# A change to a kernel

A Trainium2 kernel in raw Bass. Each change is traced through the code before it is run; then its result is given, and at the end why.

## The inputs

From the reference program:

~~~python
kernel_name = 'mk_metaformer_d1_conv_nchw256_r2_0886f8'
~~~

The reference program's inputs, by name, type and shape:

~~~text
x: float32 [16, 128, 32, 32]
L0_conv_w_qkv: float32 [768, 128]
L0_conv_w_out: float32 [128, 256]
L0_conv_b_out: float32 [128]
L0_ffn_Wr: float32 [128, 8]
L0_ffn_br: float32 [8]
L0_ffn_W1: float32 [8, 128, 128]
L0_ffn_b1: float32 [8, 128]
L0_ffn_g1: float32 [8, 128]
L0_ffn_be1: float32 [8, 128]
L0_ffn_m1: float32 [8, 128]
L0_ffn_v1: float32 [8, 128]
L0_ffn_W2: float32 [8, 128, 128]
L0_ffn_b2: float32 [8, 128]
L0_ffn_g2: float32 [8, 128]
L0_ffn_be2: float32 [8, 128]
L0_ffn_m2: float32 [8, 128]
L0_ffn_v2: float32 [8, 128]
L0_ffn_Wo: float32 [8, 128, 128]
L0_ffn_bo: float32 [8, 128]
~~~

## The kernel

This version passes the check below. Parts that the changes do not touch are left out, as marked.

~~~python
from contextlib import ExitStack
import numpy as np
import concourse.bass as bass
from concourse import mybir
F32 = mybir.dt.float32
F32R = mybir.dt.float32r
ALU = mybir.AluOpType
ACT = mybir.ActivationFunctionType
AX = mybir.AxisListType
IMAGES, C, SIDE = 16, 128, 32
PIXELS = SIDE * SIDE
CHUNKS = PIXELS // 128
HEADS, HEAD_DIM = 8, 32
LATENT = HEADS * HEAD_DIM
EXPERTS, HIDDEN = 8, 128
# ... lines 16 to 28 stand in the diff
        def keep(name, shape, dt=F32):
            return whole.enter_context(nc.sbuf_tensor(name, shape, dt))
        psum = whole.enter_context(nc.psum_tensor("psum", [128, 8, BANK], F32))
        def banks(first, n):
            return psum[:, first:first + n, :].rearrange("p b n -> p (b n)")
        w_hi = keep("w_hi", [128, 3, EXPERTS, 128], F32R)
        w_lo = keep("w_lo", [128, 3, EXPERTS, 128], F32R)
        ident = keep("ident", [128, 128])
        t2 = keep("t2", [HIDDEN, EXPERTS])
        bo_sb = keep("bo_sb", [EXPERTS, C])
        wr_sb = keep("wr_sb", [C, EXPERTS])
# ... lines 40 to 50 stand in the diff
            return ctx.enter_context(nc.sbuf_tensor(name, shape, dt))
# ... lines 52 to 58 stand in the diff
        wkT_hi = sb("wkT_hi", [C, LATENT], F32R)
        wkT_lo = sb("wkT_lo", [C, LATENT], F32R)
# ... lines 61 to 73 stand in the diff
        xn_hi = [sb(f"xn_hi{p}", [C, PIXELS], F32R) for p in range(2)]
        xn_lo = [sb(f"xn_lo{p}", [C, PIXELS], F32R) for p in range(2)]
        ek = [sb(f"ek{j}", [128, PIXELS]) for j in range(2)]
        ekT = [sb(f"ekT{j}", [128, CHUNKS, 128]) for j in range(2)]
# ... lines 78 to 84 left out
        mT_hi = sb("mT_hi", [C, C], F32R)
        mT_lo = sb("mT_lo", [C, C], F32R)
        xn2T = sb("xn2T", [128, CHUNKS, C])
        xn2 = [sb(f"xn2_{p}", [C, PIXELS]) for p in range(2)]
        st = [sb(f"st{k}", [128, CHUNKS, 6]) for k in range(2)]
        ln = [sb(f"ln{k}", [128, 8, CHUNKS]) for k in range(2)]
        p_tok, p_chan, p_k, p_e, p_g = banks(0, 2), banks(2, 2), banks(4, 2), banks(6, 1), banks(7, 1)
        attn_w = sem("attn_w")
        expert_w = sem("expert_w")
        in_loaded = [sem(f"in_loaded{p}") for p in range(2)]
        res_loaded = [sem(f"res_loaded{p}") for p in range(2)]
        x1_stored = [sem(f"x1_stored{p}") for p in range(2)]
# ... lines 97 to 123 stand in the diff
        def _(sp):
            sp.dma_start(ident[:], ident_in).then_inc(attn_w, 16)
            sp.dma_start(x_in[0][:], x[0]).then_inc(in_loaded[0], 16)
            sp.dma_start(wqkv_sb[:], w_qkv.rearrange("(t p) c -> p t c", p=128)).then_inc(attn_w, 16)
            sp.dma_start(wout_sb[:], w_out).then_inc(attn_w, 16)
            sp.dma_start(heads[:], heads_in).then_inc(attn_w, 16)
# ... lines 130 to 146 stand in the diff
                    if not isinstance(t, int) or t >= 2:
                        sp.wait_ge(x1t_done, t - 1)
# ... lines 149 to 156 stand in the diff
            rounds(sp, step)
            for p in range(2):
                sp.wait_ge(x1_stored[p], 16 * (IMAGES // 2))
                sp.wait_ge(xn2_stored[p], 16 * (IMAGES // 2))
        @block.tensor
        def _(pe):
            pe.wait_ge(attn_w, 5 * 16)
            for k in range(4):
                pe.transpose(p_tok[:, 128 * k:128 * (k + 1)], wqkv_sb[:, 2 + k, :], ident[:])
# ... lines 166 to 175 stand in the diff
                        half = slice(128 * j, 128 * (j + 1))
# ... lines 177 to 213 stand in the diff
                    turn_e(t, 0, 0)
                    turn_e(t, 0, 1)
                    add_g(t, p, 0, 0)
                    add_g(t, p, 0, 1)
# ... lines 218 to 238 stand in the diff
                    pe.wait_ge(xn_lo_done, t + 1)
                wait(pe, exp_done, 2 * t + j)
                for w, xs in ((wkT_hi, xn_hi), (wkT_lo, xn_hi), (wkT_hi, xn_lo)):
                    for n in range(2):
                        cols = slice(BANK * n, BANK * (n + 1))
                        mm = pe.matmul(p_k[:, cols], w[:, half], xs[p][:, cols],
                                       start=w is wkT_hi and xs is xn_hi, stop=xs is xn_lo, skip_group_check=True)
                mm.then_inc(k_done, 1)
# ... lines 247 to 264 stand in the diff
                                   start=chunk == 0, stop=chunk == CHUNKS - 1)
# ... lines 266 to 326 stand in the diff
                if j == 0:
                    wait(act, rsum_done, t - 1)
                nc.scalar.activation(ek[j][:], p_k, ACT.Exp, bias=negmax[:, j:j + 1],
                                     accum_out=sums[p][:, j:j + 1]).then_inc(exp_done, 1)
            rounds(act, step)
            act.wait_ge(scaled, 2)
            for k in (2, 1, 0):
                if k == 0:
                    act.wait_ge(w1_shifted, 1)
                nc.scalar.copy(w_hi[:, k].rearrange("p e h -> p (e h)"),
                               w_raw[:, k].rearrange("p e h -> p (e h)")).then_inc(w_hi_done, 1)
        @block.vector
        def _(dve):
            dve.wait_ge(wk_hi_done, 1)
# ... lines 341 to 360 stand in the diff
                    dve.wait_ge(y_done, t)
                    wait(dve, m_done, t - 1)
# ... lines 363 to 395 stand in the diff
                nc.vector.tensor_reduce(rawmax[:, j:j + 1], p_k, AX.X, ALU.max).then_inc(max_done, 1)
                dve.wait_ge(max_done, 2 * t + j + 1)
                nc.vector.tensor_scalar(negmax[:, j:j + 1], rawmax[:, j:j + 1], -1.0, None, ALU.mult).then_inc(negmax_done, 1)
            rounds(dve, step)
# ... lines 400 to 407 stand in the diff
            for n, k in enumerate((2, 1, 0)):
                dve.wait_ge(w_hi_done, n + 1)
                if k == 0:
                    dve.wait_ge(w1_shifted, 1)
                nc.vector.tensor_tensor(w_lo[:, k].rearrange("p e h -> p (e h)"), flat[k],
# ... lines 413 to 439 stand in the diff
                def then(ins):
                    nonlocal n
                    n += 1
                    ins.then_inc(ln_step, 1)
                def ready(count):
                    pool.wait_ge(ln_step, base + count)
                then(nc.gpsimd.tensor_tensor(o[:, 0], s[:, :, 1], s[:, :, 4], ALU.add))
# ... lines 447 to 455 left out
                then(nc.gpsimd.tensor_tensor(o[:, 3], o[:, 5], const[:, eps], ALU.add))
                ready(7)
                then(nc.gpsimd.tensor_tensor(o[:, 4], o[:, 3], const[:, MINUS_HALF], ALU.pow))
                ready(8)
                then(nc.gpsimd.tensor_tensor(o[:, 6], o[:, 4], const[:, ROOT_C], ALU.mult))
                ready(9)
                then(nc.gpsimd.tensor_tensor(o[:, 5], o[:, 0], o[:, 6], ALU.mult))
# ... lines 463 to 481 stand in the diff
    L2_LAG, L3_LAG = 1, 3
    with ExitStack() as ctx:
        def sb(name, shape, dt=F32):
            return ctx.enter_context(nc.sbuf_tensor(name, shape, dt))
        def sem(name):
            return ctx.enter_context(nc.semaphore(name))
        featT = sb("featT", [C, PIXELS])
# ... lines 489 to 497 left out
        bias_out = sb("bias_out", [C, PIXELS])
        xn2 = [sb(f"b_xn2_{p}", [C, PIXELS]) for p in range(2)]
        x1 = [sb(f"b_x1_{p}", [C, PIXELS]) for p in range(2)]
        xs_hi = [sb(f"xs_hi{p}", [C, PIXELS], F32R) for p in range(2)]
        xs_lo = [sb(f"xs_lo{p}", [C, PIXELS], F32R) for p in range(2)]
# ... lines 503 to 505 left out
        h2w = [sb(f"h2w_{p}", [HIDDEN, PIXELS]) for p in range(2)]
        h2_hi = [sb(f"h2_hi{p}", [HIDDEN, PIXELS], F32R) for p in range(2)]
        h2_lo = [sb(f"h2_lo{p}", [HIDDEN, PIXELS], F32R) for p in range(2)]
        z1, z2, y = [banks(0, 2), banks(2, 2)], banks(4, 2), banks(6, 2)
        xn2_loaded = [sem(f"xn2_loaded{p}") for p in range(2)]
        x1_loaded = [sem(f"x1_loaded{p}") for p in range(2)]
        out_stored = [sem(f"out_stored{p}") for p in range(2)]
        turned, feat_moved, logits_done, step_done = sem("turned"), sem("feat_moved"), sem("logits_done"), sem("step_done")
        grown_done, route_done, routeT_done, routeT_moved = sem("grown_done"), sem("route_done"), sem("routeT_done"), sem("routeT_moved")
        spread, spread_moved_act, spread_moved_dve = sem("spread"), sem("spread_moved_act"), sem("spread_moved_dve")
        bias_done, bias_moved = sem("bias_done"), sem("bias_moved")
        l1_done, l2_done, l3_done = sem("l1_done"), sem("l2_done"), sem("l3_done")
        h1_hi_done, h1_lo_done, h2_done = sem("h1_hi_done"), sem("h1_lo_done"), sem("h2_done")
        h2w_done, h2_hi_done, h2_lo_done = sem("h2w_done"), sem("h2_hi_done"), sem("h2_lo_done")
        xs_hi_done, xs_lo_done, x1_biased, out_done = sem("xs_hi_done"), sem("xs_lo_done"), sem("x1_biased"), sem("out_done")
# ... lines 521 to 531 left out
        def exists(s):
            return not isinstance(s, int) or 0 <= s < SLOTS
# ... lines 534 to 557 left out
        def _(pe):
            for n in range(CHUNKS):
                mm = pe.transpose(y[:, 128 * n:128 * (n + 1)], feat[:, n, :], ident[:])
            mm.then_inc(turned, 1)
            pe.wait_ge(feat_moved, 1)
            for n in range(CHUNKS):
                mm = pe.matmul(z2[:, EXPERTS * n:EXPERTS * (n + 1)], featT[:, 128 * n:128 * (n + 1)], wr_sb[:], start=True, stop=True)
            mm.then_inc(logits_done, 1)
            pe.wait_ge(route_done, 1)
            for n in range(CHUNKS):
                mm = pe.transpose(y[0:EXPERTS, 128 * n:128 * (n + 1)], route[:, n, :], ident[:])
            mm.then_inc(routeT_done, 1)
            for e in range(EXPERTS):
                if e >= 2:
                    pe.wait_ge((spread_moved_act, spread_moved_dve)[e % 2], e // 2)
                for n in range(CHUNKS):
                    mm = pe.transpose(z1[e % 2][:, 128 * n:128 * (n + 1)],
# ... lines 575 to 577 left out
            for n in range(2):
                mm = pe.matmul(z2[:, BANK * n:BANK * (n + 1)], bo_sb[:], routeT[:, BANK * n:BANK * (n + 1)], start=True, stop=True)
# ... lines 580 to 583 left out
            def layer(dst, which, e, hi, lo, first, last):
                for w, part in ((w_hi, hi), (w_lo, hi), (w_hi, lo)):
                    for n in range(2):
                        cols = slice(BANK * n, BANK * (n + 1))
                        mm = pe.matmul(dst[:, cols], w[:, which, e, :], part[:, cols],
                                       start=first and w is w_hi and part is hi, stop=last and part is lo, skip_group_check=True)
                return mm
            def slot(s, k, image):
                if exists(s):
                    e, p = k % EXPERTS, k // EXPERTS
                    if e == 0:
                        pe.wait_ge(xs_lo_done, image + 1)
                    wait(pe, h1_lo_done, s - 1)
                    layer(z1[k % 2], 0, e, xs_hi[p], xs_lo[p], True, True).then_inc(l1_done, 1)
                if exists(s - L2_LAG):
                    pe.wait_ge(h1_lo_done, s - L2_LAG + 1)
                    wait(pe, h2_done, s - L2_LAG)
                    r = (k - L2_LAG) % 2
                    layer(z2, 1, (k - L2_LAG) % EXPERTS, h1_hi[r], h1_lo[r], True, True).then_inc(l2_done, 1)
                if exists(s - L3_LAG):
                    e = (k - L3_LAG) % EXPERTS
                    pe.wait_ge(h2_lo_done, s - L3_LAG + 1)
                    if e == 0:
                        wait(pe, out_done, image)
                    r = (k - L3_LAG) % 2
                    layer(y, 2, e, h2_hi[r], h2_lo[r], e == 0, e == EXPERTS - 1).then_inc(l3_done, 1)
            slots(pe, slot)
        @block.scalar
        def _(act):
            act.wait_ge(turned, 1)
            nc.scalar.mul(featT[:], y, 1.0 / IMAGES).then_inc(feat_moved, 1)
            act.wait_ge(xn2_loaded[0], 16)
            nc.scalar.copy(xs_hi[0][:], xn2[0][:]).then_inc(xs_hi_done, 1)
# ... lines 617 to 619 left out
            nc.scalar.copy(routeT[:], y[0:EXPERTS, :]).then_inc(routeT_moved, 1)
            for e in range(0, EXPERTS, 2):
                act.wait_ge(spread, e + 1)
                nc.scalar.copy(route_all[:, e, :], z1[0]).then_inc(spread_moved_act, 1)
# ... lines 624 to 634 stand in the diff
                    wait(act, l2_done, s - 1)
                    nc.scalar.activation(h1_hi[r][:], z1[r], ACT.Relu).then_inc(h1_hi_done, 1)
                if exists(s - 1):
                    r, e = (k - 1) % 2, (k - 1) % EXPERTS
# ... lines 639 to 648 stand in the diff
        def _(dve):
            dve.wait_ge(xs_hi_done, 1)
            nc.vector.tensor_tensor(xs_lo[0][:], xn2[0][:], xs_hi[0][:].bitcast(F32), ALU.subtract).then_inc(xs_lo_done, 1)
            dve.wait_ge(logits_done, 1)
            nc.vector.tensor_tensor(logits[:], z2[:, 0:CHUNKS * EXPERTS].rearrange("p (n e) -> p n e", e=EXPERTS),
                                    br_sb[:].unsqueeze(1).to_broadcast([128, CHUNKS, EXPERTS]), ALU.add).then_inc(step_done, 1)
# ... lines 655 to 657 left out
            nc.vector.tensor_tensor(shifted[:], logits[:], top[:].unsqueeze(2).to_broadcast([128, CHUNKS, EXPERTS]),
                                    ALU.subtract).then_inc(step_done, 1)
            dve.wait_ge(grown_done, 1)
            nc.vector.tensor_reduce(total[:], grown[:], AX.X, ALU.add).then_inc(step_done, 1)
# ... lines 662 to 664 left out
            nc.vector.tensor_tensor(route[:], grown[:], share[:].unsqueeze(2).to_broadcast([128, CHUNKS, EXPERTS]),
                                    ALU.mult).then_inc(route_done, 1)
            for e in range(1, EXPERTS, 2):
                dve.wait_ge(spread, e + 1)
# ... lines 669 to 678 stand in the diff
                    nc.vector.scalar_tensor_tensor(out=h1_lo[r][:], in0=z1[r], scalar=0.0, in1=h1_hi[r][:].bitcast(F32),
                                                   op0=ALU.max, op1=ALU.subtract).then_inc(h1_lo_done, 1)
                if exists(s - 1):
                    r, e = (k - 1) % 2, (k - 1) % EXPERTS
                    dve.wait_ge(h2_done, s)
# ... lines 684 to 693 stand in the diff
                    dve.wait_ge(x1_biased, image)
                    nc.vector.tensor_tensor(x1[p][:], y, x1[p][:], ALU.add).then_inc(out_done, 1)
            slots(dve, slot)
# ... lines 697 to 706 stand in the diff
    import concourse.bacc as bacc
# ... lines 708 to 714 stand in the diff
        "w_out": np.asarray(L0_conv_w_out),
        "b_out": np.asarray(L0_conv_b_out).reshape(C, 1),
        "Wr": np.asarray(L0_ffn_Wr),
        "br": np.ascontiguousarray(np.broadcast_to(np.asarray(L0_ffn_br)[None, :], (128, EXPERTS))),
        "W1": np.asarray(L0_ffn_W1),
        "W2": np.asarray(L0_ffn_W2),
        "Wo": np.asarray(L0_ffn_Wo),
        "small": np.ascontiguousarray(small),
# ... lines 723 to 729 stand in the diff
    args = [nc.dram_tensor(name, a.shape, F32, kind="ExternalInput").ap() for name, a in arrays.items()]
    out = nc.dram_tensor("out_0", [IMAGES, C, PIXELS], F32, kind="ExternalOutput").ap()
    metaformer_kernel(nc, *args, out)
    result = run(nc, [arrays], core_ids=[0]).results[0]["out_0"]
    return result.reshape(IMAGES, C, SIDE, SIDE)
~~~

## The check

Each version is built for the chip and then run in the instruction-level simulator with its race detector on. The run must end, and the outputs must be finite and agree with the reference within bounds. A version can fail by a data race, a semaphore race, a deadlock, NaN or inf, wrong values, a read of memory that it has not written, or a refusal by the build. The simulator fills memory that was never written with NaN and refuses most reads of bytes that still belong to an earlier tile.

## Change 1, to the kernel above

~~~diff
--- before.py
+++ after.py
@@ -16,13 +16,14 @@
 BANK = 512
 LN_C_EPS, LN_T_EPS, BN_EPS = 1e-6, 1e-5, 1e-3
 G1, V1, B1, M1, BE1, G2, V2, B2, M2, BE2 = range(10)
-S1, T1, S2, T2 = range(4)
-QUARTER_C, ROOT_C, MINUS_HALF, LN_C_EPS_C, LN_T_EPS_C = range(5)
-CONSTANTS = {QUARTER_C: C / 4, ROOT_C: C ** 0.5, MINUS_HALF: -0.5, LN_C_EPS_C: C * LN_C_EPS, LN_T_EPS_C: C * LN_T_EPS}
+S1, T1, S2 = range(3)
+QUARTER_C, ROOT_C, MINUS_HALF, LN_C_EPS_C, LN_T_EPS_C, BN_EPS_K, ONE_C = range(7)
+CONSTANTS = {QUARTER_C: C / 4, ROOT_C: C ** 0.5, MINUS_HALF: -0.5, LN_C_EPS_C: C * LN_C_EPS, LN_T_EPS_C: C * LN_T_EPS,
+             BN_EPS_K: BN_EPS, ONE_C: 1.0 / C}
 def wait(engine, semaphore, count):
     if not isinstance(count, int) or count > 0:
         engine.wait_ge(semaphore, count)
-def metaformer_kernel(nc, x, w_qkv, w_out, b_out, Wr, br, W1, W2, Wo, small, bo, ident_in, heads_in, sel_in, out):
+def metaformer_kernel(nc, x, w_qkv, w_out, b_out, Wr, br, W1, W2, Wo, small, bo, ident_in, heads_in, out):
     x1_dram = nc.dram_tensor("x1_scratch", [IMAGES, C, PIXELS], F32, kind="Internal").ap()
     xn2_dram = nc.dram_tensor("xn2_scratch", [IMAGES, C, PIXELS], F32, kind="Internal").ap()
     with ExitStack() as whole:
@@ -40,11 +41,11 @@
         br_sb = keep("br_sb", [128, EXPERTS])
         feat = keep("feat", [128, CHUNKS, C])
         attention_block(nc, psum, banks, x, w_qkv, w_out, b_out, Wr, br, W1, W2, Wo, small, bo,
-                        ident_in, heads_in, sel_in, x1_dram, xn2_dram,
+                        ident_in, heads_in, x1_dram, xn2_dram,
                         w_hi, w_lo, ident, t2, bo_sb, wr_sb, br_sb, feat)
         expert_block(nc, banks, x1_dram, xn2_dram, w_hi, w_lo, ident, t2, bo_sb, wr_sb, br_sb, feat, out)
 def attention_block(nc, psum, banks, x, w_qkv, w_out, b_out, Wr, br, W1, W2, Wo, small, bo,
-                    ident_in, heads_in, sel_in, x1_dram, xn2_dram,
+                    ident_in, heads_in, x1_dram, xn2_dram,
                     w_hi, w_lo, ident, t2, bo_sb, wr_sb, br_sb, feat):
     with ExitStack() as ctx:
         def sb(name, shape, dt=F32):
@@ -52,7 +53,6 @@
         def sem(name):
             return ctx.enter_context(nc.semaphore(name))
         heads = sb("heads", [128, 128])
-        sel = sb("sel", [EXPERTS, EXPERTS, 128])
         wqkv_sb = sb("wqkv_sb", [128, 6, C])
         wout_sb = sb("wout_sb", [C, LATENT])
         bout_sb = sb("bout_sb", [C, 1])
@@ -61,13 +61,15 @@
         wvT = sb("wvT", [C, LATENT])
         woutT = sb("woutT", [128, 2, C])
         w_raw = sb("w_raw", [128, 3, EXPERTS, 128])
-        small_sb = sb("small_sb", [EXPERTS, 10, HIDDEN])
-        bn_std = sb("bn_std", [EXPERTS, 2, HIDDEN])
-        bn_tmp = sb("bn_tmp", [EXPERTS, 2, HIDDEN])
-        rows = sb("rows", [EXPERTS, 4, HIDDEN])
+        small_sb = sb("small_sb", [HIDDEN, 10, EXPERTS])
+        bn_std = sb("bn_std", [HIDDEN, 2, EXPERTS])
+        bn_tmp = sb("bn_tmp", [HIDDEN, 2, EXPERTS])
+        cols = sb("cols", [HIDDEN, 3, EXPERTS])
         minus_mean = sb("minus_mean", [128, 128])
+        xT = sb("xT", [128, CHUNKS, C])
+        x1T = sb("x1T", [128, CHUNKS, C])
+        ln_wait = sb("ln_wait", [128, CHUNKS])
         const = sb("const", [128, len(CONSTANTS), CHUNKS])
-        half_neg = sb("half_neg", [128, HIDDEN])
         x_in = [sb(f"x_in{p}", [C, PIXELS]) for p in range(2)]
         x_res = [sb(f"x_res{p}", [C, PIXELS]) for p in range(2)]
         xnT = [sb(f"xnT{p}", [128, CHUNKS, C]) for p in range(2)]
@@ -97,27 +99,29 @@
         xn2_stored = [sem(f"xn2_stored{p}") for p in range(2)]
         const_set = sem("const_set")
         wT_done, wk_hi_done, wT_moved = sem("wT_done"), sem("wk_hi_done"), sem("wT_moved")
-        bn_step, rows_done, bcast_done, scaled = sem("bn_step"), sem("rows_done"), sem("bcast_done"), sem("scaled")
+        bn_step, cols_done, bcast_done, scaled = sem("bn_step"), sem("cols_done"), sem("bcast_done"), sem("scaled")
         shift_done, w1_shifted, w_hi_done, w_split = sem("shift_done"), sem("w1_shifted"), sem("w_hi_done"), sem("w_split")
         k_done, ctx_done, tx_done, y_done = sem("k_done"), sem("ctx_done"), sem("tx_done"), sem("y_done")
         m_done, mx_done, e_done, g_done = sem("m_done"), sem("mx_done"), sem("e_done"), sem("g_done")
         xnt_done, x1t_done, xn2t_done = sem("xnt_done"), sem("x1t_done"), sem("xn2t_done")
         xn2_moved, exp_done, m_hi_done, norm1_done = sem("xn2_moved"), sem("exp_done"), sem("m_hi_done"), sem("norm1_done")
-        e0_moved, xn_hi_done, norm2_done = sem("e0_moved"), sem("xn_hi_done"), sem("norm2_done")
+        e_moved, xn_hi_done, norm2_done = sem("e_moved"), sem("xn_hi_done"), sem("norm2_done")
+        copy1_done, copy2_done = sem("copy1_done"), sem("copy2_done")
         g_moved, max_done, negmax_done, ctx_moved = sem("g_moved"), sem("max_done"), sem("negmax_done"), sem("ctx_moved")
         rsum_done, y_moved, stats1_done, m_lo_done = sem("rsum_done"), sem("y_moved"), sem("stats1_done"), sem("m_lo_done")
-        x1_done, e1_moved, xn_lo_done, stats2_done = sem("x1_done"), sem("e1_moved"), sem("xn_lo_done"), sem("stats2_done")
+        x1_done, xn_lo_done, stats2_done = sem("x1_done"), sem("xn_lo_done"), sem("stats2_done")
         ln_step, ln1_done, ln2_done, feat_done = sem("ln_step"), sem("ln1_done"), sem("ln2_done"), sem("feat_done")
         LN_STEPS = 10
         def rounds(engine, step):
             def valid(t):
-                return dict(a=t + 1 < IMAGES, b=0 <= t < IMAGES, c=0 <= t - 1 < IMAGES, d=0 <= t - 2 < IMAGES)
+                return dict(a=t + 1 < IMAGES, b=0 <= t < IMAGES, c=0 <= t - 1 < IMAGES, f=0 <= t - 2 < IMAGES,
+                            d=0 <= t - 3 < IMAGES)
             for t in range(-1, 4):
                 step(t, t % 2, **valid(t))
             with engine.Fori(0, (IMAGES - 6) // 2) as i:
                 for p in range(2):
-                    step(2 * i + (4 + p), p, a=True, b=True, c=True, d=True)
-            for t in range(IMAGES - 2, IMAGES + 2):
+                    step(2 * i + (4 + p), p, a=True, b=True, c=True, f=True, d=True)
+            for t in range(IMAGES - 2, IMAGES + 3):
                 step(t, t % 2, **valid(t))
         block = ctx.enter_context(nc.Block())
         @block.sync
@@ -130,17 +134,14 @@
             sp.dma_start(bout_sb[:], b_out).then_inc(attn_w, 16)
             sp.dma_start(x_in[1][:], x[1]).then_inc(in_loaded[1], 16)
             sp.dma_start(small_sb[:], small).then_inc(expert_w, 16)
-            sp.dma_start(sel[:], sel_in).then_inc(expert_w, 16)
             sp.dma_start(bo_sb[:], bo).then_inc(expert_w, 16)
             sp.dma_start(wr_sb[:], Wr).then_inc(expert_w, 16)
             sp.dma_start(br_sb[:], br).then_inc(expert_w, 16)
             for k, w in enumerate((W1, W2, Wo)):
                 sp.dma_start(w_raw[:, k], w.rearrange("e c h -> c e h")).then_inc(expert_w, 16)
-            def step(t, p, a, b, c, d):
+            def step(t, p, a, b, c, f, d):
                 q = 1 - p
-                if isinstance(t, int) and not 0 <= t < IMAGES - 2:
-                    pass
-                else:
+                if not isinstance(t, int) or 0 <= t < IMAGES - 2:
                     sp.wait_ge(tx_done, t + 1)
                     sp.dma_start(x_in[p][:], x[t + 2]).then_inc(in_loaded[p], 16)
                 if b:
@@ -149,8 +150,8 @@
                         sp.wait_ge(x1_stored[p], 8 * t - 8 * p)
                     sp.dma_start(x_res[p][:], x[t]).then_inc(res_loaded[p], 16)
                 if d:
-                    sp.wait_ge(xn2_moved, t - 1)
-                    sp.dma_start(xn2_dram[t - 2], xn2[p][:]).then_inc(xn2_stored[p], 16)
+                    sp.wait_ge(xn2_moved, t - 2)
+                    sp.dma_start(xn2_dram[t - 3], xn2[q][:]).then_inc(xn2_stored[q], 16)
                 if c:
                     sp.wait_ge(x1_done, t)
                     sp.dma_start(x1_dram[t - 1], x_res[q][:]).then_inc(x1_stored[q], 16)
@@ -166,10 +167,21 @@
             for j in range(2):
                 mm = pe.transpose(p_tok[:, BANK + 128 * j:BANK + 128 * (j + 1)], wout_sb[:, 128 * j:128 * (j + 1)], ident[:])
             mm.then_inc(wT_done, 1)
-            def step(t, p, a, b, c, d):
+            def step(t, p, a, b, c, f, d):
                 q = 1 - p
-                if b:
-                    k_half(t, p, 0)
+                if a:
+                    pe.wait_ge(in_loaded[q], 8 * t + (24 if p else 16))
+                    if isinstance(t, int) and t == -1:
+                        pe.wait_ge(wT_moved, 1)
+                    wait(pe, copy2_done, t - 2)
+                    turn(p_tok, lambda n: x_in[q][:, 128 * n:128 * (n + 1)]).then_inc(tx_done, 1)
+                if f:
+                    if a:
+                        pe.wait_ge(copy1_done, t + 2)
+                    else:
+                        wait(pe, copy2_done, t - 2)
+                    pe.wait_ge(x1_done, t - 1)
+                    turn(p_tok, lambda n: x_res[p][:, 128 * n:128 * (n + 1)]).then_inc(x1t_done, 1)
                 if c:
                     pe.wait_ge(g_moved, t)
                     for j in range(2):
@@ -177,37 +189,30 @@
                         mm = pe.matmul(p_g[:, 256 + 128 * j:256 + 128 * (j + 1)], wvT[:, half], gT[:, half], start=True, stop=True)
                     mm.then_inc(ctx_done, 1)
                 if d:
-                    pe.wait_ge(norm2_done, t - 1)
+                    pe.wait_ge(norm2_done, t - 2)
                     if b:
                         pe.wait_ge(xn_lo_done, t + 1)
-                    for n in range(CHUNKS):
-                        mm = pe.transpose(p_chan[:, 128 * n:128 * (n + 1)], xn2T[:, n, :], ident[:])
-                    mm.then_inc(xn2t_done, 1)
+                    wait(pe, x1_done, min(t - 1, IMAGES) if isinstance(t, int) else t - 1)
+                    turn(p_chan, lambda n: xn2T[:, n, :]).then_inc(xn2t_done, 1)
                 if c:
                     pe.wait_ge(ctx_moved, t)
                     for j in range(2):
                         mm = pe.matmul(p_g[:, 128 * j:128 * (j + 1)], ctxT[:, j, :], woutT[:, j, :], start=True, stop=True)
                     mm.then_inc(y_done, 1)
-                if a:
-                    pe.wait_ge(in_loaded[q], 8 * t + (24 if p else 16))
-                    if isinstance(t, int) and t == -1:
-                        pe.wait_ge(wT_moved, 1)
-                    wait(pe, norm2_done, t - 1)
-                    for n in range(CHUNKS):
-                        mm = pe.transpose(p_tok[:, 128 * n:128 * (n + 1)], x_in[q][:, 128 * n:128 * (n + 1)], ident[:])
-                    mm.then_inc(tx_done, 1)
+                if b:
+                    k_half(t, p, 0)
                 if c:
                     pe.wait_ge(y_moved, t)
                     for j in range(2):
                         mm = pe.matmul(p_g[:, 256:384], wqkv_sb[:, j, :], y_sb[:, j, :], start=j == 0, stop=j == 1)
                     mm.then_inc(m_done, 1)
                     pe.wait_ge(m_lo_done, t)
-                    wait(pe, xn2_moved, t - 1)
+                    wait(pe, xn2_moved, t - 2)
                     for n in range(2):
-                        cols = slice(BANK * n, BANK * (n + 1))
-                        pe.matmul(p_chan[:, cols], mT_hi[:], xn_hi[q][:, cols], start=True, stop=False)
-                        pe.matmul(p_chan[:, cols], mT_hi[:], xn_lo[q][:, cols], start=False, stop=False)
-                        mm = pe.matmul(p_chan[:, cols], mT_lo[:], xn_hi[q][:, cols], start=False, stop=True)
+                        cols_n = slice(BANK * n, BANK * (n + 1))
+                        pe.matmul(p_chan[:, cols_n], mT_hi[:], xn_hi[q][:, cols_n], start=True, stop=False)
+                        pe.matmul(p_chan[:, cols_n], mT_hi[:], xn_lo[q][:, cols_n], start=False, stop=False)
+                        mm = pe.matmul(p_chan[:, cols_n], mT_lo[:], xn_hi[q][:, cols_n], start=False, stop=True)
                     mm.then_inc(mx_done, 1)
                 if b:
                     k_half(t, p, 1)
@@ -218,21 +223,16 @@
                 if a:
                     pe.wait_ge(norm1_done, t + 2)
                     wait(pe, x1_done, t)
-                    for n in range(CHUNKS):
-                        mm = pe.transpose(p_chan[:, 128 * n:128 * (n + 1)], xnT[q][:, n, :], ident[:])
-                    mm.then_inc(xnt_done, 1)
-                if c:
-                    pe.wait_ge(x1_done, t)
-                    if not isinstance(t, int) or t < IMAGES:
-                        pe.wait_ge(norm1_done, min(t + 2, IMAGES) if isinstance(t, int) else t + 2)
-                    for n in range(CHUNKS):
-                        mm = pe.transpose(p_tok[:, 128 * n:128 * (n + 1)], x_res[q][:, 128 * n:128 * (n + 1)], ident[:])
-                    mm.then_inc(x1t_done, 1)
+                    turn(p_chan, lambda n: xnT[q][:, n, :]).then_inc(xnt_done, 1)
                 if b:
                     turn_e(t, 1, 0)
                     turn_e(t, 1, 1)
                     add_g(t, p, 1, 0)
                     add_g(t, p, 1, 1)
+            def turn(dst, chunk):
+                for n in range(CHUNKS):
+                    mm = pe.transpose(dst[:, 128 * n:128 * (n + 1)], chunk(n), ident[:])
+                return mm
             def k_half(t, p, j):
                 half = slice(128 * j, 128 * (j + 1))
                 if j == 0:
@@ -247,18 +247,13 @@
             def turn_e(t, j, h):
                 if h == 0:
                     pe.wait_ge(exp_done, 2 * t + j + 1)
-                if (j, h) == (0, 0):
-                    wait(pe, e1_moved, 2 * t)
-                elif j == 0 or h == 0:
-                    pe.wait_ge(e0_moved, 2 * t + (1 if j == 0 else 2))
-                else:
-                    pe.wait_ge(e1_moved, 2 * t + 1)
+                wait(pe, e_moved, 4 * t + 2 * j + h)
                 for n in range(4):
                     chunk = 4 * h + n
                     mm = pe.transpose(p_e[:, 128 * n:128 * (n + 1)], ek[j][:, 128 * chunk:128 * (chunk + 1)], ident[:])
                 mm.then_inc(e_done, 1)
             def add_g(t, p, j, h):
-                pe.wait_ge((e0_moved, e1_moved)[j], 2 * t + h + 1)
+                pe.wait_ge(e_moved, 4 * t + 2 * j + h + 1)
                 for n in range(4):
                     chunk = 4 * h + n
                     mm = pe.matmul(p_g[:, 128 * j:128 * (j + 1)], xnT[p][:, chunk, :], ekT[j][:, chunk, :],
@@ -266,61 +261,59 @@
                 if (j, h) == (1, 1):
                     mm.then_inc(g_done, 1)
             rounds(pe, step)
-            pe.wait_ge(rows_done, 1)
-            pe.wait_ge(expert_w, 8 * 16)
-            pe.wait_ge(norm2_done, IMAGES)
-            for dst, row in ((p_tok, S1), (p_k, S2)):
+            pe.wait_ge(cols_done, 1)
+            pe.wait_ge(expert_w, 7 * 16)
+            pe.wait_ge(copy2_done, IMAGES)
+            for dst, col in ((p_tok, S1), (p_k, S2)):
                 for e in range(EXPERTS):
-                    pe.matmul(dst[:, 128 * e:128 * (e + 1)], sel[:, e, :], rows[:, row, :], start=True, stop=True)
-            pe.transpose(p_g[:, 0:EXPERTS], rows[:, T2, :], ident[0:EXPERTS, 0:EXPERTS]).then_inc(bcast_done, 1)
+                    mm = pe.transpose(dst[:, 128 * e:128 * (e + 1)], cols[:, col, e:e + 1].to_broadcast([128, 128]), ident[:])
+            mm.then_inc(bcast_done, 1)
             pe.wait_ge(scaled, 1)
             pe.wait_ge(xn2_moved, IMAGES)
             for e in range(EXPERTS):
                 pe.matmul(p_chan[:, 128 * e:128 * (e + 1)], minus_mean[:], w_raw[:, 0, e, :], start=True, stop=False)
-                mm = pe.matmul(p_chan[:, 128 * e:128 * (e + 1)], sel[:, e, :], rows[:, T1, :], start=False, stop=True)
+                mm = pe.matmul(p_chan[:, 128 * e:128 * (e + 1)], cols[:, T1, e:e + 1].to_broadcast([128, 128]), ident[:],
+                               start=False, stop=True)
             mm.then_inc(shift_done, 1)
         @block.scalar
         def _(act):
             act.wait_ge(wT_done, 1)
             nc.scalar.copy(wkT_hi[:], p_tok[:, 0:LATENT]).then_inc(wk_hi_done, 1)
-            def step(t, p, a, b, c, d):
+            def step(t, p, a, b, c, f, d):
                 q = 1 - p
+                if a:
+                    act.wait_ge(tx_done, t + 2)
+                    wait(act, norm1_done, t + 1)
+                    nc.scalar.copy(xT[:], p_tok).then_inc(copy1_done, 1)
+                if f:
+                    act.wait_ge(x1t_done, t - 1)
+                    wait(act, norm2_done, t - 2)
+                    nc.scalar.copy(x1T[:], p_tok).then_inc(copy2_done, 1)
                 if d:
-                    act.wait_ge(xn2t_done, t - 1)
-                    if not isinstance(t, int) or t >= 4:
-                        act.wait_ge(xn2_stored[p], 8 * t - 16 - 8 * p)
-                    nc.scalar.activation(xn2[p][:], p_chan, ACT.Copy, bias=1.0).then_inc(xn2_moved, 1)
+                    act.wait_ge(xn2t_done, t - 2)
+                    if not isinstance(t, int) or t >= 5:
+                        act.wait_ge(xn2_stored[q], 8 * t - 24 - 8 * q)
+                    nc.scalar.activation(xn2[q][:], p_chan, ACT.Copy, bias=1.0).then_inc(xn2_moved, 1)
                 if b:
                     exp_half(t, p, 0)
                 if c:
                     act.wait_ge(m_done, t)
                     wait(act, mx_done, t - 1)
                     nc.scalar.copy(mT_hi[:], p_g[:, 256:384]).then_inc(m_hi_done, 1)
-                if a:
-                    act.wait_ge(ln1_done, t + 2)
-                    wait(act, g_done, t)
-                    for n in range(CHUNKS):
-                        ins = nc.scalar.activation(xnT[q][:, n, :], p_tok[:, 128 * n:128 * (n + 1)], ACT.Identity,
-                                                   scale=ln[0][:, 6, n:n + 1], bias=ln[0][:, 7, n:n + 1])
-                    ins.then_inc(norm1_done, 1)
-                if b:
-                    for h in range(2):
-                        act.wait_ge(e_done, 4 * t + h + 1)
-                        wait(act, g_done, t)
-                        nc.scalar.copy(ekT[0][:, 4 * h:4 * h + 4, :].rearrange("p n d -> p (n d)"), p_e).then_inc(e0_moved, 1)
+                if b:
+                    move_e(t, 0)
                     exp_half(t, p, 1)
                 if a:
                     act.wait_ge(xnt_done, t + 2)
                     wait(act, mx_done, t)
                     nc.scalar.copy(xn_hi[q][:], p_chan).then_inc(xn_hi_done, 1)
-                if c:
-                    act.wait_ge(ln2_done, t)
-                    wait(act, xn2t_done, t - 1)
-                    wait(act, feat_done, t - 1)
-                    for n in range(CHUNKS):
-                        ins = nc.scalar.activation(xn2T[:, n, :], p_tok[:, 128 * n:128 * (n + 1)], ACT.Identity,
-                                                   scale=ln[1][:, 6, n:n + 1], bias=ln[1][:, 7, n:n + 1])
-                    ins.then_inc(norm2_done, 1)
+                if b:
+                    move_e(t, 1)
+            def move_e(t, j):
+                for h in range(2):
+                    act.wait_ge(e_done, 4 * t + 2 * j + h + 1)
+                    wait(act, g_done, t)
+                    nc.scalar.copy(ekT[j][:, 4 * h:4 * h + 4, :].rearrange("p n d -> p (n d)"), p_e).then_inc(e_moved, 1)
             def exp_half(t, p, j):
                 act.wait_ge(negmax_done, 2 * t + j + 1)
                 wait(act, e_done, 4 * t + 2 * j - 2)
@@ -341,20 +334,33 @@
             nc.vector.tensor_tensor(wkT_lo[:], p_tok[:, 0:LATENT], wkT_hi[:].bitcast(F32), ALU.subtract)
             nc.vector.tensor_copy(wvT[:], p_tok[:, LATENT:2 * LATENT])
             nc.vector.tensor_copy(woutT[:].rearrange("p j c -> p (j c)"), p_tok[:, BANK:BANK + LATENT]).then_inc(wT_moved, 1)
-            def step(t, p, a, b, c, d):
+            def step(t, p, a, b, c, f, d):
                 q = 1 - p
                 if c:
                     dve.wait_ge(g_done, t)
                     wait(dve, ctx_done, t - 1)
                     nc.vector.tensor_copy(gT[:], p_g[:, 0:LATENT]).then_inc(g_moved, 1)
-                if b:
-                    head_max(t, 0)
+                if d:
+                    dve.wait_ge(ln2_done, t - 2)
+                    wait(dve, xn2t_done, t - 3)
+                    wait(dve, feat_done, t - 3)
+                    for n in range(CHUNKS):
+                        ins = nc.vector.tensor_scalar(xn2T[:, n, :], x1T[:, n, :], ln[1][:, 6, n:n + 1], ln[1][:, 7, n:n + 1],
+                                                      ALU.mult, ALU.add)
+                    ins.then_inc(norm2_done, 1)
                 if c:
                     dve.wait_ge(ctx_done, t)
                     wait(dve, y_done, t - 1)
                     for j in range(2):
                         ins = nc.vector.tensor_tensor(ctxT[:, j, :], p_g[:, 256 + 128 * j:256 + 128 * (j + 1)], heads[:], ALU.mult)
                     ins.then_inc(ctx_moved, 1)
+                if a:
+                    dve.wait_ge(copy1_done, t + 2)
+                    wait(dve, ln1_done, t + 1)
+                    for n in range(CHUNKS):
+                        ins = nc.vector.bn_stats(st[0][:, n, :], xT[:, n, :])
+                    ins.then_inc(stats1_done, 1)
+                if c:
                     dve.wait_ge(exp_done, 2 * t)
                     nc.vector.reciprocal(rsum[:], sums[q][:]).then_inc(rsum_done, 1)
                     dve.wait_ge(rsum_done, t)
@@ -363,33 +369,27 @@
                     for j in range(2):
                         ins = nc.vector.tensor_scalar(y_sb[:, j, :], p_g[:, 128 * j:128 * (j + 1)], rsum[:, j:j + 1], None, ALU.mult)
                     ins.then_inc(y_moved, 1)
-                if a:
-                    dve.wait_ge(tx_done, t + 2)
-                    wait(dve, ln1_done, t + 1)
-                    for n in range(CHUNKS):
-                        ins = nc.vector.bn_stats(st[0][:, n, :], p_tok[:, 128 * n:128 * (n + 1)])
-                    ins.then_inc(stats1_done, 1)
+                if b:
+                    head_max(t, 0)
                 if c:
                     dve.wait_ge(m_hi_done, t)
                     nc.vector.tensor_tensor(mT_lo[:], p_g[:, 256:384], mT_hi[:].bitcast(F32), ALU.subtract).then_inc(m_lo_done, 1)
+                if f:
+                    dve.wait_ge(copy2_done, t - 1)
+                    wait(dve, ln2_done, t - 2)
+                    for n in range(CHUNKS):
+                        ins = nc.vector.bn_stats(st[1][:, n, :], x1T[:, n, :])
+                    ins.then_inc(stats2_done, 1)
+                if c:
                     dve.wait_ge(mx_done, t)
                     dve.wait_ge(res_loaded[q], 8 * t + (0 if q else 8))
                     nc.vector.scalar_tensor_tensor(out=x_res[q][:], in0=p_chan, scalar=bout_sb[:, 0:1], in1=x_res[q][:],
                                                    op0=ALU.add, op1=ALU.add).then_inc(x1_done, 1)
                 if b:
                     head_max(t, 1)
-                    for h in range(2):
-                        dve.wait_ge(e_done, 4 * t + h + 3)
-                        nc.vector.tensor_copy(ekT[1][:, 4 * h:4 * h + 4, :].rearrange("p n d -> p (n d)"), p_e).then_inc(e1_moved, 1)
                 if a:
                     dve.wait_ge(xn_hi_done, t + 2)
                     nc.vector.tensor_tensor(xn_lo[q][:], p_chan, xn_hi[q][:].bitcast(F32), ALU.subtract).then_inc(xn_lo_done, 1)
-                if c:
-                    dve.wait_ge(x1t_done, t)
-                    wait(dve, ln2_done, t - 1)
-                    for n in range(CHUNKS):
-                        ins = nc.vector.bn_stats(st[1][:, n, :], p_tok[:, 128 * n:128 * (n + 1)])
-                    ins.then_inc(stats2_done, 1)
             def head_max(t, j):
                 dve.wait_ge(k_done, 2 * t + j + 1)
                 wait(dve, exp_done, 2 * t + j - 1)
@@ -400,8 +400,7 @@
             dve.wait_ge(bcast_done, 1)
             flat = [w_raw[:, k].rearrange("p e h -> p (e h)") for k in range(3)]
             nc.vector.tensor_tensor(flat[0], flat[0], p_tok, ALU.mult).then_inc(scaled, 1)
-            nc.vector.tensor_tensor(flat[1], flat[1], p_k, ALU.mult)
-            nc.vector.tensor_copy(t2[:], p_g[:, 0:EXPERTS]).then_inc(scaled, 1)
+            nc.vector.tensor_tensor(flat[1], flat[1], p_k, ALU.mult).then_inc(scaled, 1)
             dve.wait_ge(shift_done, 1)
             dve.wait_ge(scaled, 2)
             nc.vector.tensor_tensor(flat[0], flat[0], p_chan, ALU.add).then_inc(w1_shifted, 1)
@@ -413,27 +412,28 @@
                                         w_hi[:, k].rearrange("p e h -> p (e h)").bitcast(F32), ALU.subtract).then_inc(w_split, 1)
         @block.gpsimd
         def _(pool):
-            nc.gpsimd.memset(half_neg[:], -0.5).then_inc(const_set, 1)
             nc.gpsimd.memset(minus_mean[:], -1.0 / 128).then_inc(const_set, 1)
             nc.gpsimd.memset(feat[:], 0.0).then_inc(const_set, 1)
             for k, value in CONSTANTS.items():
                 nc.gpsimd.memset(const[:, k], value).then_inc(const_set, 1)
-            pool.wait_ge(const_set, 3 + len(CONSTANTS))
+            pool.wait_ge(const_set, 2 + len(CONSTANTS))
             steps = [0]
             def bn(ins):
                 steps[0] += 1
                 ins.then_inc(bn_step, 1)
                 pool.wait_ge(bn_step, steps[0])
-            pool.wait_ge(expert_w, 8 * 16)
-            for k, (g, v, b, m, be, s, t) in enumerate(((G1, V1, B1, M1, BE1, S1, T1), (G2, V2, B2, M2, BE2, S2, T2))):
-                bn(nc.gpsimd.tensor_scalar(bn_std[:, k], small_sb[:, v], BN_EPS, None, ALU.add))
-                bn(nc.gpsimd.tensor_tensor(bn_tmp[:, k], bn_std[:, k], half_neg[0:EXPERTS, :], ALU.pow))
-                bn(nc.gpsimd.tensor_tensor(rows[:, s], bn_tmp[:, k], small_sb[:, g], ALU.mult))
+            pool.wait_ge(expert_w, 7 * 16)
+            for k, (g, v, b, m, be, s) in enumerate(((G1, V1, B1, M1, BE1, S1), (G2, V2, B2, M2, BE2, S2))):
+                bn(nc.gpsimd.tensor_tensor(bn_std[:, k], small_sb[:, v], const[:, BN_EPS_K], ALU.add))
+                bn(nc.gpsimd.tensor_tensor(bn_tmp[:, k], bn_std[:, k], const[:, MINUS_HALF], ALU.pow))
+                bn(nc.gpsimd.tensor_tensor(cols[:, s], bn_tmp[:, k], small_sb[:, g], ALU.mult))
                 bn(nc.gpsimd.tensor_tensor(bn_std[:, k], small_sb[:, b], small_sb[:, m], ALU.subtract))
-                bn(nc.gpsimd.tensor_tensor(bn_tmp[:, k], bn_std[:, k], rows[:, s], ALU.mult))
-                bn(nc.gpsimd.tensor_tensor(bn_std[:, k], bn_tmp[:, k], small_sb[:, be], ALU.add))
-                bn(nc.gpsimd.tensor_scalar(rows[:, t], bn_std[:, k], 1.0 / 128 if k == 0 else 1.0, None, ALU.mult))
-            nc.gpsimd.tensor_copy(bn_tmp[:], bn_std[:]).then_inc(rows_done, 1)
+                bn(nc.gpsimd.tensor_tensor(bn_tmp[:, k], bn_std[:, k], cols[:, s], ALU.mult))
+                if k == 0:
+                    bn(nc.gpsimd.tensor_tensor(bn_std[:, k], bn_tmp[:, k], small_sb[:, be], ALU.add))
+                    bn(nc.gpsimd.tensor_tensor(cols[:, T1], bn_std[:, k], const[:, ONE_C], ALU.mult))
+                else:
+                    nc.gpsimd.tensor_tensor(t2[:], bn_tmp[:, k], small_sb[:, be], ALU.add).then_inc(cols_done, 1)
             def statistics(k, base, eps, done):
                 s, o = st[k], ln[k]
                 n = 0
@@ -463,19 +463,31 @@
                 ready(10)
                 nc.gpsimd.tensor_tensor(o[:, 7], o[:, 5], const[:, MINUS_HALF], ALU.mult).then_inc(done, 1)
                 assert n == LN_STEPS
-            def step(t, p, a, b, c, d):
-                before = LN_STEPS * (min(max(t + 1, 0), IMAGES) + min(max(t - 1, 0), IMAGES)) if isinstance(t, int) else 2 * LN_STEPS * t
+            def step(t, p, a, b, c, f, d):
+                q = 1 - p
+                if isinstance(t, int):
+                    before = LN_STEPS * (min(t + 1, IMAGES) + max(t - 2, 0))
+                else:
+                    before = 2 * LN_STEPS * t - LN_STEPS
+                if d:
+                    pool.wait_ge(norm2_done, t - 2)
+                    wait(pool, feat_done, t - 3)
+                    nc.gpsimd.tensor_tensor(feat[:], feat[:], xn2T[:], ALU.add).then_inc(feat_done, 1)
                 if a:
                     pool.wait_ge(stats1_done, t + 2)
                     wait(pool, norm1_done, t + 1)
                     statistics(0, before, LN_C_EPS_C, ln1_done)
-                if c:
-                    pool.wait_ge(stats2_done, t)
-                    wait(pool, norm2_done, t - 1)
+                    pool.wait_ge(ln1_done, t + 2)
+                    wait(pool, g_done, t)
+                    nc.gpsimd.tensor_tensor(ln_wait[:], const[:, ONE_C], const[:, ONE_C], ALU.add)
+                    for n in range(CHUNKS):
+                        ins = nc.gpsimd.tensor_scalar(xnT[q][:, n, :], xT[:, n, :], ln[0][:, 6, n:n + 1], ln[0][:, 7, n:n + 1],
+                                                      ALU.mult, ALU.add)
+                    ins.then_inc(norm1_done, 1)
+                if f:
+                    pool.wait_ge(stats2_done, t - 1)
+                    wait(pool, norm2_done, t - 2)
                     statistics(1, before + (LN_STEPS if a else 0), LN_T_EPS_C, ln2_done)
-                    pool.wait_ge(norm2_done, t)
-                    wait(pool, feat_done, t - 1)
-                    nc.gpsimd.tensor_tensor(feat[:], feat[:], xn2T[:], ALU.add).then_inc(feat_done, 1)
             rounds(pool, step)
 def expert_block(nc, banks, x1_dram, xn2_dram, w_hi, w_lo, ident, t2, bo_sb, wr_sb, br_sb, feat, out):
     SLOTS = IMAGES * EXPERTS
@@ -624,11 +636,6 @@
             act.wait_ge(bias_done, 1)
             nc.scalar.copy(bias_out[:], z2).then_inc(bias_moved, 1)
             def slot(s, k, image):
-                if exists(s - 2):
-                    r = k % 2
-                    act.wait_ge(h2w_done, s - 1)
-                    wait(act, l3_done, s - 3)
-                    nc.scalar.copy(h2_hi[r][:], h2w[r][:]).then_inc(h2_hi_done, 1)
                 if exists(s):
                     r = k % 2
                     act.wait_ge(l1_done, s + 1)
@@ -639,10 +646,15 @@
                     act.wait_ge(l2_done, s)
                     wait(act, h2w_done, s - 2)
                     nc.scalar.activation(h2[r][:], z2, ACT.Relu, bias=t2[:, e:e + 1]).then_inc(h2_done, 1)
-                if k % EXPERTS == 5 and exists(s + EXPERTS):
+                if exists(s - 2):
+                    r = k % 2
+                    act.wait_ge(h2w_done, s - 1)
+                    wait(act, l3_done, s - 3)
+                    nc.scalar.copy(h2_hi[r][:], h2w[r][:]).then_inc(h2_hi_done, 1)
+                if k % EXPERTS == 4 and exists(s + EXPERTS):
                     p = 1 - k // EXPERTS
                     act.wait_ge(xn2_loaded[p], 8 * image + (16 if p else 24))
-                    wait(act, l1_done, s - 5)
+                    wait(act, l1_done, s - 4)
                     nc.scalar.copy(xs_hi[p][:], xn2[p][:]).then_inc(xs_hi_done, 1)
             slots(act, slot)
         @block.vector
@@ -669,10 +681,6 @@
                 nc.vector.tensor_copy(route_all[:, e, :], z1[1]).then_inc(spread_moved_dve, 1)
             dve.wait_ge(spread_moved_act, EXPERTS // 2)
             def slot(s, k, image):
-                if exists(s - 2):
-                    r = k % 2
-                    dve.wait_ge(h2_hi_done, s - 1)
-                    nc.vector.tensor_tensor(h2_lo[r][:], h2w[r][:], h2_hi[r][:].bitcast(F32), ALU.subtract).then_inc(h2_lo_done, 1)
                 if exists(s):
                     r = k % 2
                     dve.wait_ge(h1_hi_done, s + 1)
@@ -684,10 +692,10 @@
                     wait(dve, h2_hi_done, s - 2)
                     wait(dve, h2_lo_done, s - 2)
                     nc.vector.tensor_tensor(h2w[r][:], h2[r][:], route_all[:, e, :], ALU.mult).then_inc(h2w_done, 1)
-                if k % EXPERTS == 5 and exists(s + EXPERTS):
-                    p = 1 - k // EXPERTS
-                    dve.wait_ge(xs_hi_done, image + 2)
-                    nc.vector.tensor_tensor(xs_lo[p][:], xn2[p][:], xs_hi[p][:].bitcast(F32), ALU.subtract).then_inc(xs_lo_done, 1)
+                if exists(s - 2):
+                    r = k % 2
+                    dve.wait_ge(h2_hi_done, s - 1)
+                    nc.vector.tensor_tensor(h2_lo[r][:], h2w[r][:], h2_hi[r][:].bitcast(F32), ALU.subtract).then_inc(h2_lo_done, 1)
                 if k % EXPERTS == 2 and exists(s - EXPERTS):
                     p = 1 - k // EXPERTS
                     dve.wait_ge(l3_done, s - 2)
@@ -697,10 +705,19 @@
         @block.gpsimd
         def _(pool):
             pool.wait_ge(bias_moved, 1)
-            with pool.Fori(0, IMAGES // 2) as i:
-                for p in range(2):
-                    pool.wait_ge(x1_loaded[p], 16 * i + 16)
-                    nc.gpsimd.tensor_tensor(x1[p][:], x1[p][:], bias_out[:], ALU.add).then_inc(x1_biased, 1)
+            def bias_x1(b, p):
+                pool.wait_ge(x1_loaded[p], 8 * b + (8 if p else 16))
+                nc.gpsimd.tensor_tensor(x1[p][:], x1[p][:], bias_out[:], ALU.add).then_inc(x1_biased, 1)
+            def split_low(b, p):
+                pool.wait_ge(xs_hi_done, b + 1)
+                nc.gpsimd.tensor_tensor(xs_lo[p][:], xn2[p][:], xs_hi[p][:].bitcast(F32), ALU.subtract).then_inc(xs_lo_done, 1)
+            bias_x1(0, 0)
+            with pool.Fori(0, IMAGES // 2 - 1) as i:
+                for p in (1, 0):
+                    split_low(2 * i + (1 if p else 2), p)
+                    bias_x1(2 * i + (1 if p else 2), p)
+            split_low(IMAGES - 1, 1)
+            bias_x1(IMAGES - 1, 1)
 def kernel(x, L0_conv_w_qkv, L0_conv_w_out, L0_conv_b_out, L0_ffn_Wr, L0_ffn_br, L0_ffn_W1, L0_ffn_b1, L0_ffn_g1,
            L0_ffn_be1, L0_ffn_m1, L0_ffn_v1, L0_ffn_W2, L0_ffn_b2, L0_ffn_g2, L0_ffn_be2, L0_ffn_m2, L0_ffn_v2,
            L0_ffn_Wo, L0_ffn_bo):
@@ -708,7 +725,7 @@
     from concourse.bass_utils import run_bass_kernel_spmd as run
     small = np.stack([np.asarray(a) for a in (
         L0_ffn_g1, L0_ffn_v1, L0_ffn_b1, L0_ffn_m1, L0_ffn_be1,
-        L0_ffn_g2, L0_ffn_v2, L0_ffn_b2, L0_ffn_m2, L0_ffn_be2)], axis=1)
+        L0_ffn_g2, L0_ffn_v2, L0_ffn_b2, L0_ffn_m2, L0_ffn_be2)]).transpose(2, 0, 1)
     arrays = {
         "x": np.asarray(x).reshape(IMAGES, C, PIXELS),
         "w_qkv": np.asarray(L0_conv_w_qkv),
@@ -723,7 +740,6 @@
         "bo": np.asarray(L0_ffn_bo),
         "ident": np.eye(128, dtype=np.float32),
         "heads": np.kron(np.eye(128 // HEAD_DIM), np.ones((HEAD_DIM, HEAD_DIM))).astype(np.float32),
-        "sel": np.repeat(np.eye(EXPERTS, dtype=np.float32)[:, :, None], 128, axis=2),
     }
     nc = bacc.Bacc("TRN2", target_bir_lowering=False, num_devices=1)
     arrays = {f"in_{name}": np.ascontiguousarray(a) for name, a in arrays.items()}
~~~

### Trace

1. Hunks in order.
- Constants: `S1, T1, S2`, two more `const` rows; `sel_in` dropped.
- Buffers: `sel`, `half_neg`, `rows` go; `cols`, `xT`, `x1T`, `ln_wait` come; batch-norm buffers become [128, n, 8].
- Semaphores: `e_moved`, `copy1_done`, `copy2_done`, `cols_done`. `rounds` gains stage f (image t-2), moves d to image t-3 and ends at t = 18.
- SP: the `xn2` store moves to image t-3, buffer q.
- PE: reordered; p_tok (banks 0-1), p_chan (2-3), p_g (7); new broadcast transposes.
- ACT: copies p_tok into `xT`/`x1T`; moves both `ekT` halves.
- DVE: statistics read SBUF; writes `xn2T`.
- Pool: batch norm by columns; writes `xnT`.
- Expert block: `h2_hi`/`h2_lo` move later; `xs_hi` at k = 4; Pool makes `xs_lo` from image 1 on.
- Host: `small` transposed.

2. Are the column shapes and counts right? `.transpose(2, 0, 1)` turns [10, 8, 128] into [128, 10, 8]. `const[:, BN_EPS_K]` is [128, CHUNKS] = [128, 8], equal to [128, EXPERTS]. `const_set` reaches 2 + 7 = 9, the waited value. `expert_w` receives small, bo, wr, br and three weights: 7 increments of 16. `t2` is written under that name by the Pool line ending in `cols_done`. Space shrinks: about 13 KiB leaves and 8 KiB arrives per partition.

3. Do the broadcast transposes compute the scales? `cols[:, col, e:e + 1].to_broadcast([128, 128])` as the stationary operand against `ident` gives out[m, n] = cols[n], wanted for multiplying `w_raw`[c, e, h]. Its partition dimension still steps one row; only the free step is 0. The T1 matmul adds cols[h] with `start=False` directly after its own `start=True` group on those columns. This closes.

4. Does `rounds` cover every image? a runs t = -1..14, b 0..15, c 1..16, f 2..17, d 3..18. Five Fori trips give t = 4..13. For SP and ACT, image t-3 has parity q, and `8 * t - 24 - 8 * q` is 0 at t = 4 (q = 1) and 16 at t = 5 (q = 0): right. Pool's `before` at t = 4 is 20·4 - 10 = 70 = 10·(5 + 2): right.

5. Can p_tok be overwritten while ACT copies it? At t = 0 and 1, `wait(pe, copy2_done, t - 2)` is absent, but PE ended the previous step with `norm1_done` ≥ t+1, and Pool's norm1 follows copy1 through `stats1_done`. At t = 2 likewise. In f, `copy1_done` ≥ t+2 covers the copy just issued for image t+1. At t = 3 a waits `copy2_done` ≥ 1. At t = 17, `copy2_done` ≥ 15 covers image 14. p_tok closes.

6. Do the new SBUF buffers race? `xT`: ACT waits `norm1_done` t+1 before rewriting. `x1T`: ACT waits `norm2_done` t-2. `xnT[q]`: Pool waits `g_done` t, which covers the image t-1 reader. `xn2T`: DVE waits `xn2t_done` and `feat_done` t-3. `x_res[p]`: SP waits `x1t_done` t-1, which is now met in step t after PE's f; that f needs image t-2's `x1_done` and an ACT copy out of p_tok, neither of which waits for this load, so no cycle forms.

7. Is there a cycle within a middle step, t = 5? PE: tx(6), x1t(3), ctx(4), xn2t(2), y(4), k0(5), m(4), mx(4), k1. DVE: gT, norm2(2), ctxT, stats1(6), y_sb, max0, mT_lo, stats2, x1. ACT: copy1(6), copy2(3), xn2(2), exp0, mT_hi. Each consumer finds its producer earlier in the other queue: m waits `y_moved`, issued by DVE before max0. norm2(2) needs `ln2_done` from Pool's step 4. No cycle.

8. Is p_chan guarded at each reuse? In a middle step xn2t waits `xn_lo_done` t+1 and `x1_done` t-1; mx then waits `xn2_moved` t-2; xnt waits `x1_done` t. At t = 16: xn2t(13), then mx(15) behind `xn2_moved` ≥ 14. At t = 17: c is false, xn2t(14) waits `x1_done` min(16, 16) = 16, covering x1(15).

9. At t = 18, a, b, c and f are all false, so PE goes straight to d. It waits `norm2_done` ≥ 16 and `x1_done` ≥ min(17, 16) = 16, then `turn(p_chan, lambda n: xn2T[:, n, :])`. The last reader of p_chan is ACT's step 17 line `nc.scalar.activation(xn2[q][:], p_chan, ACT.Copy, bias=1.0).then_inc(xn2_moved, 1)` for image 14, count 15. The `xn2_moved` wait stands only under c, whose last step is 16 and value 14. Does another chain reach count 15?

10. Follow `norm2_done` = 16 backwards. DVE at t = 18 waits `ln2_done` 16, `xn2t_done` 15 and `feat_done` 15. `xn2t_done` 15 is PE's own finished transpose, not ACT's read of it. `feat_done` 15 is Pool after `norm2_done` 15. `ln2_done` 16 comes from Pool statistics after `stats2_done` 16, from DVE after `copy2_done` 16. In ACT's step 17, copy2 (image 15) stands before the xn2 activation (image 14), so its completion says nothing of the later read. SP does wait `xn2_moved` 15, but PE and DVE wait on nothing from that store. PE's `pe.wait_ge(xn2_moved, IMAGES)` stands after the rounds. So ACT's read of banks 2-3 and PE's write of them have no ordering. The Trainium skill's PSUM page requires a semaphore guard by bank × quadrant for such a pair. The Pool chain probably makes the read finish first in time, but nothing enforces that.

11. Expert block. `split_low` visits b = 1..15: i = 6 gives 13 and 14, then 15. `xs_hi_done` ≥ 16 is reached. The first DVE `xs_lo_done` increment precedes Pool's: `xs_hi_done` 2 follows ACT's `l1_done` wait, and PE's l1 waited `xs_lo_done` 1. Before `xs_hi` is rewritten, ACT's `l1_done` ≥ s-4 covers every layer-1 read of image b-2. The moved `h2_hi`/`h2_lo` still precede their L3 use: l3(s-3) needs `h2_lo`(s-3), which stands in DVE's slot s-1. `x1_loaded` values 8b+8 and 8b+16 match the old ones. The SP loop there is left out and is not judged.

12. Weighing: arithmetic, space and progress hold. The extra pipeline stage leaves t = 17 and t = 18 with consecutive uses of p_chan and no `xn2_moved` wait between them. The missing order exists on every schedule, so the detector is expected to report PE's last transpose of `xn2T` against ACT's copy of image 14. Values would likely still be right, which leaves a data race as the first failure.

Verdict before the run: it fails with a data race (chance of passing: 7 in 100).

### Result

The version failed with a data race.

~~~text
PsumBankConflict: PSUM bank conflict (core 0): PE WRITE(psum) and the earlier Activation READ(psum) both use PSUM bank 2, partitions 0-31, and nothing orders them: the earlier instruction is Activation instruction #176 and engine PE is only synchronized with Activation instructions through #175.
Prior Instruction I-1529 : ACT Activation wait:S[xn2_stored0]>=112 out=[dt.float32@xn2_0_set:[[1024, 128], [1, 1024]]] in=[dt.float32@psum_set+1024:[[4096, 128], [1, 1024]], 1, 1, 0] func=ActivationFunctionType.Copy  update:S[xn2_moved]++1
Current Instruction I-1161 :  PE Matmult wait:S[x1_done]>=16 out=[dt.float32@psum_set+1024:[[4096, 128], [1, 128]]] in=[dt.float32@ident_set:[[128, 128], [1, 128]], dt.float32@xn2T_set:[[1024, 128], [1, 128]]] start_tensor_calc=True stop_tensor_calc=True is_transpose=True tile_size=(128, 128) tile_position=(0, 0) 
~~~

## Trying a fix

Steps 9 and 10 found this. Activation #176, waiting `xn2_stored0` >= 112 = 8 * 17 - 24, is ACT's read for image 14 at t = 17. The PE Matmult behind `x1_done` >= 16 is the first `xn2T` transpose at t = 18; it lacks `xn2_moved` >= 15 = t - 3.

~~~diff
--- before.py
+++ after.py
@@ -194,4 +194,5 @@
                         pe.wait_ge(xn_lo_done, t + 1)
                     wait(pe, x1_done, min(t - 1, IMAGES) if isinstance(t, int) else t - 1)
+                    wait(pe, xn2_moved, t - 3)
                     turn(p_chan, lambda n: xn2T[:, n, :]).then_inc(xn2t_done, 1)
                 if c:
~~~

At t = 18 the new wait asks for 15, which ACT reaches in its step 17 without needing a later PE instruction. At t = 3 it asks for 0 and is dropped. From t = 4 to 16 the previous step's mx already waited for the same count, so no cycle arises. No count or buffer changes. The remaining risk is a fault hidden behind this one, likeliest in the expert block, whose SP loop is left out. Chance of passing: 84 in 100.

The patched version passed the check.

The run confirms that one `xn2_moved` wait ends the report and exposes no second fault in the simulator; the patched version was not run on a chip. The patch cures the fault. The forecast's range stops short: mx in t = 16 waits for 14, so the new wait adds nothing at t = 17 either, and only t = 18 gains order. It gives up PE's freedom to start that transpose before ACT's read ends. The line could equally stand before the `norm2_done` wait.

## Why change 1 failed

The rule, from the message and the PSUM page, is that two engines on one bank and quadrant need a semaphore between them. In the passing kernel ACT itself produced `norm2_done`, after the previous `xn2` read in its queue, so `pe.wait_ge(norm2_done, t - 1)` covered that read. The change moved it to DVE and put stage d one round later, so that d runs at t = 17 and t = 18 with no `mx`, and so no `xn2_moved` wait, between its two writes of p_chan. Both parts were needed: with d at image t-2, the `mx` wait of t = 16 would still have covered the last read.

On a chip an overlap would raise `PSUM_COLLISION`; whether the long DVE and Pool chain prevents it was not run.

The trace in hindsight. The forecast before the first run was right, by the real cause. Steps 9 and 10 decided it: one found the `xn2_moved` guard missing from the last round, the other that the remaining chain stops at the copy ahead of the read in ACT's queue. Step 11 left the unseen SP loop of the expert block unjudged, and steps 10 and 12 guessed that the read would finish in time, which no run shows. The patched version, which differs by the one added wait, supports the closures on arithmetic, progress and the expert block in the simulator.

To carry over. When a producing step moves to another engine, list the earlier accesses that its semaphore had also ordered through the old engine's queue, and check the drain rounds where the guards of other stages no longer run.
